# A change to a kernel

A Trainium2 kernel in raw Bass. Each change is traced through the code before it is run; then its result is given, and at the end why.

## The inputs

The reference program's inputs, by name, type and shape:

~~~text
L0_attn_hidden_states: float32 [4, 512, 512]
L0_attn_q_weight: float32 [512, 512]
L0_attn_q_scale: float32 [512]
L0_attn_k_weight: float32 [128, 512]
L0_attn_k_scale: float32 [128]
L0_attn_v_weight: float32 [128, 512]
L0_attn_v_scale: float32 [128]
L0_attn_o_weight: float32 [512, 512]
L0_attn_o_scale: float32 [512]
L0_ffn_w1: float32 [1792, 512]
L0_ffn_mean_w1: float32 [1792, 512]
L0_ffn_w2: float32 [512, 1792]
L0_ffn_mean_w2: float32 [512, 1792]
L0_ffn_w3: float32 [1792, 512]
L0_ffn_mean_w3: float32 [1792, 512]
~~~

## The kernel

This version passes the check below. Parts that the changes do not touch are left out, as marked.

~~~python
import numpy as np
import concourse.bass as bass
from concourse import mybir
from contextlib import ExitStack
FP32 = mybir.dt.float32
FP32R = mybir.dt.float32r
BF16 = mybir.dt.bfloat16
I32 = mybir.dt.int32
I8 = mybir.dt.int8
ALU = mybir.AluOpType
ACT = mybir.ActivationFunctionType
AX = mybir.AxisListType
P = 128
BATCH, SEQ, HID = 4, 512, 512
HEADS, KV_HEADS = 32, 8
HEAD_DIM = HID // HEADS
REP = HEADS // KV_HEADS
GROUPS = BATCH * KV_HEADS
INTER = 1792
KT = HID // P
# ... lines 21 to 27 stand in the diff
FLT_MAX = float(np.finfo(np.float32).max)
GUARD = 1e6
SHIFT_MAX = 3e38
ROWS = 3 * HEAD_DIM
# ... lines 32 to 34 left out
RING3 = (4, 5, 7)
ITEMS = (KTILE, QT, VTILE, QT + 1, QT + 2, QT + 3)
# ... lines 37 to 55 stand in the diff
def positive(eng, sem, value):
    if not isinstance(value, int) or value > 0:
        eng.wait_ge(sem, value)
# ... lines 59 to 65 stand in the diff
    def link(self, ins):
        ins.then_inc(self.sem, 1)
        self.k += 1
        self.eng.wait_ge(self.sem, self.base + self.k)
# ... lines 70 to 75 left out
def decoder_layer(nc, x, q_w, q_s, k_w, k_s, v_w, v_s, o_w, o_s, w1, m1, w2, m2, w3, m3, out):
# ... lines 77 to 79 left out
    def sems(name, n):
        return [sem(f"{name}{i}") for i in range(n)]
    def region(scope):
        return lambda name, shape, dt=FP32: scope.enter_context(nc.sbuf_tensor(name, shape, dt))
# ... lines 84 to 91 left out
    half = keep("minus_half", [P, NT])
    ones = keep("ones", [P, P])
    signs_o = keep("signs_o", [P, KT, HID], FP32R)
    fac_row = keep("fac_row", [P, 2, KT, P])
    sums = keep("sums", [P, P])
    dtot = keep("dtot", [P, 3])
# ... lines 98 to 105 stand in the diff
    q_slot = [mid(f"q_slot{s}", [P, 2, SEQ], FP32R) for s in range(4)]
    k_slot = [mid(f"k_slot{s}", [P, SEQ], FP32R) for s in range(4)]
    v_slot = [mid(f"v_slot{s}", [P, TT, 32]) for s in range(V_SLOTS)]
    nmx = [mid(f"nmx{s}", [P, REP * TT]) for s in range(2)]
    shift = [mid(f"shift{s}", [REP * TT, 2, P], FP32R) for s in range(2)]
    u_sb = [mid(f"u_sb{s}", [P, SEQ]) for s in range(2)]
    with ExitStack() as scope:
        sb = region(scope)
# ... lines 114 to 120 stand in the diff
        signs = sb("signs_qkv", [P, KT, BIT_IN], FP32R)
        scl = sb("scl", [P, WTILES])
        wstat = sb("wstat", [P, 6, WTILES])
# ... lines 124 to 155 left out
    with ExitStack() as scope:
        sb = region(scope)
        sb("below_sgn", [P, 2144])
        sgn = sb("sgn", [P, IT, 3, HID], I8)
    with ExitStack() as scope:
# ... lines 161 to 164 left out
        res = sb("res", [P, TT, HID])
    psum = ctx.enter_context(nc.psum_tensor("psum", [P, 8, 512], FP32))
# ... lines 167 to 173 stand in the diff
    wstat_ok = sem("wstat_ok")
    oscale_ok = sem("oscale_ok")
    sgn_ok = sem("sgn_ok")
    sgnT_ok = sem("sgnT_ok")
    signs_ok = sem("signs_ok")
# ... lines 179 to 187 left out
    xl_ok = sem("xl_ok")
# ... lines 189 to 194 left out
    yg_ok = sem("yg_ok")
    qh_ok = sem("qh_ok")
    ql_ok = sem("ql_ok")
    part_out = sems("part_out", Q_RING)
    vT_mm = sem("vT_mm")
    v_ok = sem("v_ok")
    slot_in = sems("slot_in", 4)
    slot_init = sem("slot_init")
    first_in = sem("first_in")
# ... lines 204 to 209 left out
    shift_in = sems("shift_in", 4)
    t_mm = sem("t_mm")
    exp_ok = sem("exp_ok")
# ... lines 213 to 219 stand in the diff
    sums_in = sem("sums_in")
    rec_out = sem("rec_out")
# ... lines 222 to 244 left out
    m_in = sems("m_in", RING)
# ... lines 246 to 257 left out
    hl_ok = sem("hl_ok")
    d_mm = sem("d_mm")
# ... lines 260 to 270 stand in the diff
    LAST_G = GROUPS - 1
# ... lines 272 to 282 stand in the diff
        return (6, 7, 6, 7)[n] if isinstance(b, int) else (6, 7, GATE, UP)[n]
    block = ctx.enter_context(nc.Block())
    SLOT_LOADS = 4 * 16
    STORES = 3 * 16
    def loaded(g):
        return SLOT_LOADS * (g // 4 + 1) + (FIRST_LOADS - SLOT_LOADS if g % 4 == 0 else 0)
    def stored(b, i):
        return STORES * ((5 * b + i) // Q_RING + 1)
    def first_heads(eng, part, jj, done):
        src = (q_hi, q_hi, q_lo)[part][1]
        for h in range(2):
# ... lines 294 to 304 stand in the diff
                          q_dram[g, 2 * h:2 * h + 2].rearrange("j r t -> r j t")).then_inc(done, 16)
            eng.dma_start(k_slot[s][HALF * h:HALF * h + ROWS].bitcast(FP32), k_dram[g]).then_inc(done, 16)
    def beside(g, kt):
        b, at = g // KV_HEADS + 1, 4 * (g % KV_HEADS) + kt
        if b == BATCH:
            return ("project", PROJECT_AT.index(at)) if at in PROJECT_AT else None
        at -= LATER[b]
        if XT_AT <= at < XT_AT + KT:
            return "xT", b, at - XT_AT
# ... lines 314 to 321 left out
        for kt in range(TT):
# ... lines 323 to 333 left out
    def ring_free(eng, user):
# ... lines 335 to 338 left out
        if kind == "max":
            eng.wait_ge(sh_lo, which[0] + 1)
        elif kind == "score":
            eng.wait_ge(exp_ok, score_number(*which) + 1)
        elif kind == "xT":
            eng.wait_ge(xe_ok, 4 * (which[0] - 1) + which[1] + 1)
        elif kind == "item" and which[2] == 0:
            eng.wait_ge(y0_ok, NI * (which[0] - 1) + which[1] + 1)
        elif kind == "item":
            eng.wait_ge(yq_ok, NI * which[0] + which[1] + 1)
        elif kind == "project":
            eng.wait_ge(oy_ok, which[0] + 1)
        else:
            eng.wait_ge(v_ok, which[0] + 1)
    @block.sync
    def _(sp):
        def load_tokens(b, t0, tiles):
            sp.dma_start(xn[:, t0:t0 + tiles, :], x[b].rearrange("(t p) c -> p t c", p=P)[:, t0:t0 + tiles, :]
                         ).then_inc(x_in[b], 16)
        def store_item(b, i):
# ... lines 359 to 365 stand in the diff
                return q_dram[g:g + 2, :, r:r + HEAD_DIM, :].rearrange("g j d t -> (g j) d t")
            sp.wait_ge(qh_ok, c + 1)
            sp.dma_start(place((0, HEAD_DIM)[i == 0]), hi).then_inc(part_out[c % Q_RING], 16)
            sp.dma_start(place((HEAD_DIM, 2 * HEAD_DIM)[i == 0]), hi).then_inc(part_out[c % Q_RING], 16)
            sp.wait_ge(ql_ok, c + 1)
            sp.dma_start(place((2 * HEAD_DIM, 0)[i == 0]), lo).then_inc(part_out[c % Q_RING], 16)
        def group_stored(g):
# ... lines 373 to 391 stand in the diff
        def load_shift(g, s):
            for part, ready in enumerate((sh_hi, sh_lo)):
                r = ROWS + part
                sp.wait_ge(ready, g + 1)
                sp.dma_start(q_slot[s][r:P:HALF].bitcast(FP32).rearrange("h j (t c) -> h (j t) c", c=P),
                             shift[s % 2][:, part, :].bitcast(FP32)).then_inc(shift_in[s], 16)
        def store_values(g, s):
            sp.wait_ge(u_ok, g + 1)
            sp.dma_start(u_dram.rearrange("b k r c t -> (b k r c) t")[bass.ds(P * g, P)], u_sb[s % 2][:]
                         ).then_inc(u_out[s % 2], 16)
# ... lines 402 to 412 stand in the diff
                sp.dma_start(sums[2 * REP * TT * k:2 * REP * TT * (k + 1)],
                             u_dram[bass.ds(b, 1), k, :, HEAD_DIM, :].rearrange("o r (q t) -> (o r) q t", q=TT)
                             ).then_inc(sums_in, 16)
        def load_residual(b, t0, tiles):
            sp.dma_start(x1[:, t0:t0 + tiles, :], x[bass.ds(b, 1)].rearrange("o (t p) c -> (o p) t c", p=P)[:, t0:t0 + tiles, :]
                         ).then_inc(x_again, 16)
        def load_weighted(b, kt):
            sp.dma_start(an[:, kt, :], u_dram[bass.ds(b, 1), kt].rearrange("o r c t -> (o r) c t")[:, 0:HEAD_DIM, :]
# ... lines 421 to 426 left out
        def store_reciprocals(b):
            sp.wait_ge(rec_ok, b + 1)
            settle(sp)
            sp.dma_start(rec_dram[bass.ds(b, 1)].rearrange("o h (q t) -> (o h q) t", q=TT), sums[:]).then_inc(rec_out, 16)
        def spread_reciprocals(b, kt):
            heads = rec_dram[bass.ds(b, 1), 2 * REP * kt:2 * REP * (kt + 1), :].rearrange("o h t -> (o h) t")
            sp.dma_start(al[:, kt, :].bitcast(FP32), heads.unsqueeze(1).to_broadcast([2 * REP, HEAD_DIM, SEQ])
                         ).then_inc(an_in, 16)
        def load_reciprocals(b):
            store_reciprocals(b)
            sp.wait_ge(rec_out, 16 * (b + 1))
# ... lines 438 to 451 stand in the diff
            if g < LAST_G:
                load_shift(g + 1, (s + 1) % 4)
            if g + 3 < GROUPS:
                positive(sp, t_mm, 16 * g)
                group_stored(g + 3)
                load_group(sp, g + 3, (s + 3) % 4, slot_in[(s + 3) % 4])
            if g > 0:
# ... lines 459 to 479 stand in the diff
                    sp.wait_ge(u_out[p], 16 * KV_HEADS // 2)
                load_sums(0)
            if b == BATCH - 2 and at == SLICES - 4:
                store_reciprocals(0)
                sp.wait_ge(v_ok, BATCH)
# ... lines 485 to 488 left out
            if b == BATCH - 1 and at == 0:
# ... lines 490 to 493 left out
            if b == BATCH - 1 and at == 4:
                for kt in range(1, KT):
                    spread_reciprocals(0, kt)
# ... lines 497 to 506 stand in the diff
        store_values(LAST_G, 3)
        def store_residual(b):
            sp.wait_ge(x1_ok, 4 * (b + 1))
            settle(sp)
            sp.dma_start(x1_dram[bass.ds(4 * b, 4)].rearrange("t p c -> p t c"), x1[:]).then_inc(x1_out, 16)
        for e in range(RING, IT):
            sp.wait_ge(wT_mm, 3 * (e - RING + 1))
            load_tile(e, stage[e % RING], (m1, m3, m2), m_in[e % RING])
        store_residual(0)
        for p in range(2):
            sp.wait_ge(u_out[p], 16 * GROUPS // 2)
        def finish_batch(b):
# ... lines 519 to 521 left out
            sp.dma_start(res[:], x1_dram[bass.ds(4 * b, TT)].rearrange("t p c -> p t c")).then_inc(res_in, 16)
# ... lines 523 to 547 left out
    def _(pool):
# ... lines 549 to 552 left out
        pool.wait_ge(const_ok, 2)
        nc.gpsimd.tensor_copy(ident16[:], ident[:]).then_inc(const_ok, 1)
# ... lines 555 to 561 stand in the diff
            pool.wait_ge(stat_ch, 9 * (b + 1))
            c = slice(TT * b, TT * (b + 1))
            nc.gpsimd.tensor_tensor(rstd[:, c], ve[:, c], half[:, c], ALU.pow).then_inc(rstd_ok, 1)
        token_factor(0)
        pool.wait_ge(rstd_ok, 1)
        for s in range(4):
            for h in range(2):
                nc.gpsimd.memset(k_slot[s][HALF * h + 32:HALF * h + HALF].bitcast(FP32), 1.0).then_inc(slot_init, 1)
        pool.wait_ge(slot_init, 8)
        for s in range(V_SLOTS):
            nc.gpsimd.memset(v_slot[s][:, :, HEAD_DIM:], 1.0).then_inc(slot_init, 1)
        def fill_values(g):
            nc.gpsimd.tensor_copy(v_slot[g % V_SLOTS][:, :, 0:HEAD_DIM], v_sb[:, g, :, :]).then_inc(vs_ok, 1)
        def norm_tokens(b, t):
            n = TT * b + t
            if t == 0:
                token_factor(b)
                pool.wait_ge(rstd_ok, b + 1)
            nc.gpsimd.tensor_scalar(xn[:, t, :], xn[:, t, :], mv[:, n, 0:1], rstd[:, n:n + 1],
                                    ALU.subtract, ALU.mult).then_inc(xn_ok, 1)
        pool.wait_ge(slot_init, 8 + V_SLOTS)
        def split_tokens(b, kt):
# ... lines 584 to 590 left out
            nc.gpsimd.tensor_tensor(lo, raw, hi.bitcast(FP32), ALU.subtract).then_inc(xl_ok, 1)
        def guard_item(b, i):
# ... lines 593 to 597 left out
            else:
                pool.wait_ge(ql_ok, 5 * b + (-1, 0, 1, 2, None, 3)[i])
            nc.gpsimd.tensor_scalar(alt, y, GUARD, -GUARD, ALU.min, ALU.max).then_inc(mask_ok, 1)
            nc.gpsimd.tensor_scalar(mask, y, wstat[:, 4, m:m + 1], 0.0, ALU.mult, ALU.is_equal).then_inc(mask_ok, 1)
        def split_item(b, i):
            c, n = 5 * b + STORED.index(i), NI * b + i
            pool.wait_ge(yg_ok, n + 1)
            if c >= Q_RING:
                pool.wait_ge(part_out[c % Q_RING], STORES * (c // Q_RING))
            if Q_RING <= c < Q_RING + 2:
                pool.wait_ge(slot_in[0], FIRST_LOADS)
                pool.wait_ge(first_in, FIRST_POOL)
            nc.gpsimd.tensor_copy(q_hi[c % Q_RING][:], g_alt[n % 2][:]).then_inc(qh_ok, 1)
# ... lines 611 to 638 stand in the diff
            nc.gpsimd.tensor_tensor(an[:, kt, :], an[:, kt, :], al[:, kt, :].bitcast(FP32), ALU.mult).then_inc(aT_ok, 1)
        def lo_attended_here(kt):
            pool.wait_ge(ah_ok, kt + 1)
            nc.gpsimd.tensor_tensor(al[:, kt, :], an[:, kt, :], ah[:, kt, :].bitcast(FP32), ALU.subtract).then_inc(al_ok, 1)
# ... lines 643 to 657 left out
        def pool_slice(g, kt):
            b, at = g // KV_HEADS, 4 * (g % KV_HEADS) + kt
            if 4 * g + kt == 3:
                split_item(0, 5)
            if kt == 3 and g + 2 < GROUPS:
                positive(pool, pv_mm, 4 * g)
                if (g + 2) % KV_HEADS == 0:
                    pool.wait_ge(v_ok, (g + 2) // KV_HEADS + 1)
# ... lines 666 to 668 left out
            if b + 1 < BATCH:
                now = at - LATER[b + 1]
# ... lines 671 to 692 left out
        def norm_factor(b):
            pool.wait_ge(ve2_ok, b + 1)
            nc.gpsimd.tensor_tensor(rstd2[:], ve2[:], half[:, 0:TT], ALU.pow).then_inc(rstd2_ok, 1)
# ... lines 696 to 713 left out
    def _(act):
        act.nop(nofuse=True).then_inc(silu_ok, CREDIT)
        def load_weight(src, t0, tiles, done):
            act.dma_start(w_nat[:, t0:t0 + tiles, :], src.rearrange("(t p) c -> p t c", p=P)).then_inc(done, 16)
        load_weight(k_w, KTILE, 1, w_in[0])
        load_weight(v_w, VTILE, 1, w_in[0])
        def magnitude(m):
            nc.scalar.activation(w_sgn[:, m, :], w_nat[:, m, :], ACT.Abs, accum_out=wstat[:, 0, m:m + 1]).then_inc(abs_ok, 1)
        def sign_tile(m):
            nc.scalar.activation(w_sgn[:, m, :], w_nat[:, m, :], ACT.Sign, scale=wstat[:, 2, m:m + 1]).then_inc(sgn_ok, 1)
        def signs_out(m):
            n = SIGN_ORDER.index(m)
            act.wait_ge(sgnT_ok, n + 1)
            dst = signs[:, :, m * P:(m + 1) * P] if m < OT else signs_o[:, :, (m - OT) * P:(m - OT + 1) * P]
            src = BANK[SIGN_BANK[n % 2]].bitcast(BF16)[:, 0:HID].rearrange("p (t c) -> p t c", c=P)
            nc.scalar.activation(dst, src, ACT.Copy).then_inc(signs_ok, 1)
        def scale_item(b, i, bank, half=None):
            n = NI * b + i
            c = slice(0, SEQ) if half is None else slice(HSEQ * half, HSEQ * (half + 1))
            if half == 0:
                act.wait_ge(q0_mm, NI * (b - 1) + i + 1)
            else:
                act.wait_ge(q_mm, n + 1)
            positive(act, yg_ok, n + 1 - Y_RING)
            nc.scalar.activation(yq[n % 2][:, c], BANK[bank][:, c], ACT.Copy, scale=wstat[:, 3, ITEMS[i]:ITEMS[i] + 1]
                                 ).then_inc(y0_ok if half == 0 else yq_ok, 1)
        def hi_item(i):
            act.wait_ge(yg_ok, i + 1)
            nc.scalar.activation(q_hi[STORED.index(i)][:], g_alt[i % 2][:], ACT.Copy).then_inc(qh_ok, 1)
        def values_out(b, bank):
            act.wait_ge(vT_mm, b + 1)
            nc.scalar.activation(v_sb[:, KV_HEADS * b:KV_HEADS * (b + 1), :, :],
                                 BANK[bank].rearrange("p (t h d) -> p h t d", t=TT, d=HEAD_DIM), ACT.Copy).then_inc(v_ok, 1)
# ... lines 747 to 790 stand in the diff
            nc.scalar.activation(fac_row[:, a, :, :].rearrange("p t c -> p (t c)"), BANK[FAC_BANK[a]], ACT.Copy).then_inc(fac_ok, 1)
        scale_item(0, 5, 5)
        def beside_out(user):
            kind, b, *which = user
            bank = ring_bank(user)
            if kind == "xT":
                kt = which[0]
                act.wait_ge(xT_ok, 4 * b + kt + 1)
                nc.scalar.activation(xn[:, :, kt * P:(kt + 1) * P], BANK[bank].rearrange("p (t c) -> p t c", c=P),
# ... lines 800 to 812 left out
        def act_slice(g, kt):
            for j in J_ORDER:
# ... lines 815 to 819 left out
                nc.scalar.activation(probs[kt][:, j, :], BANK[ring_bank(("score", g, kt, j))], ACT.Exp,
                                     scale=HEAD_DIM ** -0.5).then_inc(exp_ok, 1)
            if kt == 0 and g > 0:
                copy_u(g - 1)
            k = 4 * g + kt - SLICES * (BATCH - 1) - ATTENDED_AT - 1
            if 0 <= k < KT:
                hi_attended(0, k)
            for e in range(IT):
# ... lines 828 to 836 stand in the diff
            if g >= 2:
                act.wait_ge(u_out[g % 2], 16 * (g // 2))
            nc.scalar.activation(u_sb[g % 2][:], BANK[6], ACT.Copy).then_inc(u_ok, 1)
        for g in range(GROUPS):
# ... lines 841 to 843 left out
        def weights_out(e):
            for k, dst in enumerate((w1T, w3T, w2T)):
                act.wait_ge(wT_mm, 3 * e + k + 1)
                nc.scalar.activation(dst[:, e, :], BANK[3 * (e % 2) + k], ACT.Copy).then_inc(wT_ok, 1)
        for p in range(2):
            act.wait_ge(u_out[p], 16 * GROUPS // 2)
# ... lines 850 to 888 left out
    def _(dve):
# ... lines 890 to 894 left out
        def token_stats(b, t):
            if b == 0:
                dve.wait_ge(x0_in[t], 16)
            elif t == 0:
                dve.wait_ge(x_in[b], 32)
            v.bn_stats(stats[:, TT * b + t, :], xn[:, t, :]).then_inc(stat_ch, 1)
        def token_means(b):
# ... lines 902 to 905 left out
            c = slice(TT * b, TT * (b + 1))
            v.tensor_scalar(ve[:, c], mv[:, c, 1], EPS, None, ALU.add).then_inc(stat_ch, 1)
# ... lines 908 to 914 stand in the diff
            chain.link(v.tensor_tensor(wstat[:, 5, c], wstat[:, 1, c], scl[:, c], ALU.mult))
            chain.link(v.tensor_scalar(wstat[:, 0, c], wstat[:, 5, c], 0.0, 0.0, ALU.mult, ALU.is_equal))
            v.tensor_scalar(wstat[:, 4, c], wstat[:, 0, c], -1.0, 1.0, ALU.mult, ALU.add)
            v.tensor_scalar(wstat[:, 3, c], wstat[:, 5, c], -FLT_MAX, FLT_MAX, ALU.max, ALU.min).then_inc(oscale_ok, 1)
        for t in range(TT):
            token_stats(0, t)
        token_means(0)
        weight_scales(0)
# ... lines 923 to 931 stand in the diff
            if n < 3:
                dve.wait_ge(mask0_ok, 2 * n + 2)
# ... lines 934 to 937 left out
        def guard(i):
            y, alt, mask, m = yq[i % 2][:], g_alt[i % 2][:], g_mask[i % 2][:], ITEMS[i]
            dve.wait_ge(yq_ok, i + 1)
            if i >= 2:
                dve.wait_ge(ql_ok, 1)
            v.tensor_scalar(alt, y, GUARD, -GUARD, ALU.min, ALU.max).then_inc(mask0_ok, 1)
            v.tensor_scalar(mask, y, wstat[:, 4, m:m + 1], 0.0, ALU.mult, ALU.is_equal).then_inc(mask0_ok, 1)
            select_item(0, i)
        def lo_item(i):
            c = STORED.index(i)
            dve.wait_ge(qh_ok, c + 1)
            v.tensor_tensor(q_lo[c % Q_RING][:], g_alt[i % 2][:], q_hi[c % Q_RING][:].bitcast(FP32), ALU.subtract).then_inc(ql_ok, 1)
        for kt in range(KT):
# ... lines 951 to 963 stand in the diff
            pair = psum[:, 2 * jj:2 * jj + 2, :]
            column = nmx[g % 2][:].rearrange("p (h j t) -> p h j t", h=2, j=2)[:, :, jj, q]
            v.tensor_reduce(column, pair, AX.X, ALU.max, negate=True).then_inc(s_max, 1)
        def split_shift(g):
# ... lines 968 to 970 left out
            src = BANK[ring_bank(("max", g))][0:REP * TT, 0:P]
            v.tensor_scalar(shift[g % 2][:, 0, :], src, -SHIFT_MAX, SHIFT_MAX, ALU.max, ALU.min).then_inc(sh_hi, 1)
            dve.wait_ge(sh_hi, g + 1)
            v.scalar_tensor_tensor(shift[g % 2][:, 1, :], src, -SHIFT_MAX, shift[g % 2][:, 0, :].bitcast(FP32),
                                   ALU.max, ALU.subtract).then_inc(sh_lo, 1)
# ... lines 976 to 982 left out
        def lo_attended(b, kt):
            dve.wait_ge(ah_ok, 4 * b + kt + 1)
            v.tensor_tensor(al[:, kt, :], an[:, kt, :], ah[:, kt, :].bitcast(FP32), ALU.subtract).then_inc(al_ok, 1)
# ... lines 986 to 990 left out
        def scale_output(b, t, bank):
            dve.wait_ge(o_mm, 4 * b + t + 1)
            v.tensor_tensor(oy[:], BANK[bank], row[0], ALU.mult).then_inc(oy_ok, 1)
# ... lines 994 to 1016 left out
        def output_stats(t):
            dve.wait_ge(x1_ok, t + 1)
            c_chain.link(v.bn_stats(st2[:, t, :], x1[:, t, :]))
# ... lines 1020 to 1023 left out
        def second_norm(b, chain):
            settle(dve)
            for t in range(TT):
                last = v.bn_aggr(mv2[:, t, :], st2[:, t, :])
# ... lines 1028 to 1031 left out
            for t in range(TT):
                v.tensor_scalar(an[:, t, :], x1[:, t, :], mv2[:, t, 0:1], rstd2[:, t:t + 1],
                                ALU.subtract, ALU.mult).then_inc(xn2_ok, 1)
        per_batch = TT * 5 + 1
        c_chain = Chain(dve, c_ch)
        def weight_totals():
            dve.wait_ge(facc_ok, 3 * IT)
            v.tensor_reduce(dtot[:], dsum[:], AX.X, ALU.add).then_inc(dtot_ok, 1)
        def weight_means():
            dve.wait_ge(ctot_mm, 1)
            v.tensor_scalar(coeff[:], BANK[MEAN_BANK][:, 0:3], 1.0 / (INTER * HID), None, ALU.mult).then_inc(coeff_ok, 1)
        def dve_slice(g, kt):
            b, at = g // KV_HEADS, 4 * (g % KV_HEADS) + kt
            n = 8 * g + 2 * kt + S_AHEAD
            if b == BATCH - 1 and at - 1 in PROJECT_AT:
                t = PROJECT_AT.index(at - 1)
                if t == 0:
                    dve.wait_ge(fac_ok, 2)
                scale_output(0, t, ring_bank(("project", t)))
            for a in range(2):
# ... lines 1052 to 1061 stand in the diff
                        if at - LATER[b + 1] == ITEM_AT[i] + PRED_LAG:
                            select_item(b + 1, i)
# ... lines 1064 to 1067 left out
            if b == BATCH - 2 and at == INVERT_AT:
                invert_sums(0)
            if b == BATCH - 1:
                if at - 2 in PROJECT_AT:
                    select_output(PROJECT_AT.index(at - 2))
                if at - 4 in PROJECT_AT:
                    output_stats(PROJECT_AT.index(at - 4))
            if 4 * g + kt == TOTALS_SLICE:
                weight_totals()
            if 4 * g + kt == COEFF_SLICE:
# ... lines 1078 to 1094 stand in the diff
        for e in range(IT):
            slot = e % RING
            dve.wait_ge(m_in[slot], 48 * (e // RING + 1))
            for k in range(3):
                v.scalar_tensor_tensor(stage[slot][:, k, :], sgn[:, e, k, :], coeff[:, k:k + 1], stage[slot][:, k, :],
# ... lines 1100 to 1104 left out
        def lo_gate_up(done, src, parity):
            for k, w in enumerate((w1T, w3T)):
                dve.wait_ge(wh_ok, done + k + 1)
                v.tensor_tensor(wl[parity][:, k, :], w[:, bass.ds(src, 1), :].rearrange("p o c -> p (o c)"),
                                wh[parity][:, k, :].bitcast(FP32), ALU.subtract).then_inc(wl_ok, 1)
        def dve_tile(b, e, src, nxt, p):
# ... lines 1111 to 1115 left out
            v.tensor_tensor(hl[p][:], gate[:], hh[p][:].bitcast(FP32), ALU.subtract).then_inc(hl_ok, 1)
            dve.wait_ge(dh_ok, n + 1)
            v.tensor_tensor(dl[p][:], w2T[:, bass.ds(src, 1), :].rearrange("p o c -> p (o c)"),
                            dh[p][:].bitcast(FP32), ALU.subtract).then_inc(dl_ok, 1)
# ... lines 1120 to 1153 left out
    def _(pe):
# ... lines 1155 to 1157 left out
        def transpose_signs(m):
            n = SIGN_ORDER.index(m)
            pe.wait_ge(sgn_ok, n + 1)
            positive(pe, signs_ok, n - 1)
            for kt in range(KT):
                last = tr(BANK[SIGN_BANK[n % 2]].bitcast(BF16)[:, kt * P:(kt + 1) * P], w_sgn[:, m, kt * P:(kt + 1) * P], ident16[:])
            last.then_inc(sgnT_ok, 1)
        def transpose_tokens(b, kt, bank):
# ... lines 1166 to 1176 stand in the diff
        def transpose_values_in(b, bank):
            n = NI * b + VALUES
            pe.wait_ge(yg_ok, n + 1)
            for t in range(TT):
                last = tr(BANK[bank][:, t * P:(t + 1) * P], g_alt[n % 2][:, t * P:(t + 1) * P], ident[:])
            last.then_inc(vT_mm, 1)
        def first_item(i):
            positive(pe, yq_ok, i - 1)
# ... lines 1185 to 1191 stand in the diff
            for kt in range(KT):
# ... lines 1193 to 1215 stand in the diff
                    last = tr(BANK[FAC_BANK[a]][:, t * P:(t + 1) * P], wstat[:, 3 + a, OT + t:OT + t + 1].to_broadcast([P, P]), ident[:])
                last.then_inc(fac_mm, 1)
        def beside_in(user):
# ... lines 1219 to 1227 left out
            elif kind == "item":
                if which[0] == 0:
                    pe.wait_ge(xl_ok, KT * (b + 1))
# ... lines 1231 to 1233 left out
        def scores(nn):
            g, q, jj = nn // 8, nn % 8 // 2, nn % 2
            s = g % 4
            if nn % 8 == 0:
                pe.wait_ge(slot_in[s], loaded(g))
                if g == 0:
                    pe.wait_ge(first_in, FIRST_POOL)
            positive(pe, s_max, nn - 1)
            for h in (1, 0):
                rows = slice(HALF * h, HALF * h + ROWS)
                last = mm(BANK[2 * jj + h], q_slot[s][rows, jj, q * P:(q + 1) * P], k_slot[s][rows, :], start=True, stop=True)
            last.then_inc(s_mm, 1)
# ... lines 1246 to 1249 left out
        def shifted_scores(g, kt, j):
# ... lines 1251 to 1254 left out
            h, jj = divmod(j, 2)
# ... lines 1256 to 1258 left out
        def weigh_values(g, kt):
# ... lines 1260 to 1263 left out
            for j in range(REP):
                last = mm(psum[32 * j:32 * j + 32, 6, :], v_slot[g % V_SLOTS][:, kt, :], probs[kt][:, j, :],
                          start=(kt == 0), stop=(kt == TT - 1))
            last.then_inc(pv_mm, 1)
        def project(b, t, bank):
# ... lines 1269 to 1273 left out
            for kt in range(KT):
                mm(BANK[bank], ah[:, kt, t * P:(t + 1) * P], signs_o[:, kt, :], start=(kt == 0), stop=False)
                last = mm(BANK[bank], al[:, kt, t * P:(t + 1) * P], signs_o[:, kt, :],
                          start=False, stop=(kt == KT - 1))
            last.then_inc(o_mm, 1)
        def transpose_norm(b, kt):
# ... lines 1280 to 1287 left out
            for t in range(TT):
                last = tr(BANK[norm_bank(b, kt)][:, t * P:(t + 1) * P], an[:, t, kt * P:(kt + 1) * P], ident[:])
            last.then_inc(x2T_mm, 1)
        def pe_slice(g, kt):
# ... lines 1292 to 1304 left out
            elif g > 0:
# ... lines 1306 to 1308 left out
            if 4 * g + kt == MEANS_SLICE:
                pe.wait_ge(dtot_ok, 1)
                pe.wait_ge(s_max, S_USES)
# ... lines 1312 to 1330 stand in the diff
        for g in range(GROUPS):
            for kt in range(TT):
                pe_slice(g, kt)
        weigh_values(LAST_G, TT - 1)
        pe.wait_ge(u_ok, GROUPS)
        for e in range(IT):
            for k in range(3):
# ... lines 1338 to 1342 left out
                for t in range(TT):
                    last = tr(BANK[3 * (e % 2) + k][:, t * P:(t + 1) * P], stage[e % RING][:, k, t * P:(t + 1) * P], ident[:])
                last.then_inc(wT_mm, 1)
# ... lines 1346 to 1354 left out
        def gate_up(n, p, start=None):
            for k, (bank, used, done) in enumerate(((GATE, silu_ok, g_mm), (UP, h_ok, u_mm))):
                pe.wait_ge(wl_ok, 2 * n + k + 1)
                pe.wait_ge(used, CREDIT + n)
                for kt in range(KT):
                    c = slice(kt * P, (kt + 1) * P)
                    last = three(BANK[bank], wh[p][:, k, c], wl[p][:, k, c], fxh[:, kt, :], fxl[:, kt, :],
                                 kt == 0, kt == KT - 1)
                last.then_inc(done, 1)
        def down(n, p, first, final):
            pe.wait_ge(dl_ok, n + 1)
            pe.wait_ge(hl_ok, CREDIT + n + 1)
            for t in range(TT):
                c = slice(t * P, (t + 1) * P)
                last = three(BANK[DOWN + t], hh[p][:, c], hl[p][:, c], dh[p][:], dl[p][:], first, final)
            last.then_inc(d_mm, 1)
# ... lines 1371 to 1399 left out
def kernel(**inputs):
# ... lines 1401 to 1406 left out
    for name in _INS:
        a = _np.ascontiguousarray(inputs[name])
        arrays[f"in_{name}_dram"] = a
        args.append(nc.dram_tensor(f"in_{name}_dram", a.shape, _mybir.dt.from_np(a.dtype), kind="ExternalInput").ap())
    for i, (shape, dtype) in enumerate(_OUTS):
        dt = _mybir.dt.from_np(_np.dtype(dtype))
        args.append(nc.dram_tensor(f"out_{i}_dram", shape, dt, kind="ExternalOutput").ap())
# ... lines 1414 to 1416 left out
~~~

## The check

Each version is built for the chip and then run in the instruction-level simulator with its race detector on. The run must end, and the outputs must be finite and agree with the reference within bounds. A version can fail by a data race, a semaphore race, a deadlock, NaN or inf, wrong values, a read of memory that it has not written, or a refusal by the build. The simulator fills memory that was never written with NaN and refuses most reads of bytes that still belong to an earlier tile.

## Change 1, to the kernel above

~~~diff
--- before.py
+++ after.py
@@ -21,7 +21,7 @@
 TT = SEQ // P
 NT = BATCH * TT
 IT = INTER // P
-QT, KTILE, VTILE, OT = 0, 4, 5, 6
+KTILE, VTILE, QT, OT = 0, 1, 2, 6
 WTILES = 10
 BIT_IN = 768
 EPS = 1e-5
@@ -37,19 +37,19 @@
 VALUES = ITEMS.index(VTILE)
 STORED = tuple(i for i in range(len(ITEMS)) if i != VALUES)
 SLICES = KV_HEADS * TT
-LATER = (None, 3, 0, 0)
-XT_AT, SPLIT_AT, STATS_AT, AGGR_AT = 0, 1, 14, 18
-NORM_AT = (24, 26, 28, 30)
+LATER = (None, 2, 0, 0)
+XT_AT, SPLIT_AT, STATS_AT, AGGR_AT = 0, 1, 18, 22
+NORM_AT = (24, 25, 27, 28)
 ITEM_AT = tuple(5 + 3 * i for i in range(len(ITEMS)))
 GUARD_LAG, PRED_LAG = 2, 4
 VT_AT = 16
 STORE_AT = (8, 12, 16, 20, 24)
 TOKENS_AT = (4, 8)
-SELECT_AT = (2, 7)
-INVERT_AT, ATTENDED_AT = 27, 9
-PROJECT_AT = (22, 24, 26, 28)
+SELECT_AT = (6, 11)
+INVERT_AT, ATTENDED_AT = 27, 12
+PROJECT_AT = (20, 22, 24, 26)
 HSEQ = SEQ // 2
-DIFF_AT = tuple(range(5, 112, 8))
+DIFF_AT = tuple(range(8, 113, 8))
 SIGN_LAG = 2
 Q_RING = 3
 V_SLOTS = 3
@@ -59,7 +59,7 @@
 def settle(eng):
     eng.nop(nofuse=True)
 Y_RING = 2
-RING = 4
+RING, RING_HERE = 5, 4
 class Chain:
     def __init__(self, eng, sem):
         self.eng, self.sem, self.base, self.k, self.saved = eng, sem, 0, 0, 0
@@ -98,8 +98,7 @@
     coeff = keep("coeff", [P, 3])
     until_c = ExitStack()
     mid = region(until_c)
-    stage = [mid(f"stage{p}", [P, 3, HID]) for p in range(RING)]
-    wn, mn = stage[0::2], stage[1::2]
+    stage = [mid(f"stage{p}", [P, 3, HID]) for p in range(RING_HERE)]
     v_sb = mid("v_sb", [P, GROUPS, TT, HEAD_DIM])
     dsum = mid("dsum", [P, 3, IT])
     yq = [mid(f"yq{s}", [P, SEQ]) for s in range(Y_RING)]
@@ -114,7 +113,8 @@
         w_nat = sb("w_nat", [P, WTILES, HID])
         w_sgn = sb("w_sgn", [P, WTILES, HID], BF16)
     probs = [mid(f"probs{s}", [P, REP, SEQ]) for s in range(TT)]
-    mid("below_late", [P, 1280])
+    stage.append(mid("stage4", [P, 3, HID]))
+    wn, mn = stage[0::2], stage[1::2]
     with ExitStack() as scope:
         sb = region(scope)
         xn = sb("xn", [P, TT, HID])
@@ -167,7 +167,7 @@
     BANK = [psum[:, i, :] for i in range(8)]
     x0_in = sems("x0_in", TT)
     x_in = sems("x_in", BATCH)
-    w_in = sems("w_in", 3)
+    w_in = sems("w_in", 4)
     scl_in = sem("scl_in")
     const_ok = sem("const_ok")
     abs_ok = sem("abs_ok")
@@ -213,7 +213,7 @@
     pv_mm = sem("pv_mm")
     u_ok = sem("u_ok")
     u_out = sems("u_out", 2)
-    fw_in = sems("fw_in", 2)
+    fw_in = sems("fw_in", 3)
     fd_ok = sem("fd_ok")
     fsgn_ok = sem("fsgn_ok")
     facc_ok = sem("facc_ok")
@@ -260,11 +260,11 @@
     res_in = sem("res_in")
     res_ok = sem("res_ok")
     out_done = sem("out_done")
-    WEIGHT_SETS = ((KTILE, 2), (QT, 4), (OT, 4))
+    WEIGHT_SETS = ((KTILE, 3), (QT + 1, 3), (OT, 4))
     SIGN_ORDER = (KTILE, VTILE, QT, QT + 1, QT + 2, QT + 3, OT, OT + 1, OT + 2, OT + 3)
     SIGN_BANK = (6, 7)
     FAC_BANK = (6, 7)
-    FIRST_LOADS, FIRST_POOL = 8 * 16, 10 * 16
+    FIRST_LOADS, FIRST_POOL = 12 * 16, 6 * 16
     VT_BANK = 6
     WARM = 40
     NI = len(ITEMS)
@@ -272,11 +272,10 @@
     GATE, UP, DOWN = 0, 1, 2
     NORM_STEP = KT + TT
     LAG = 4
-    MT = KTILE + 2
     CREDIT = 4
     S_AHEAD = 14
     S_USES = GROUPS * 8
-    TOTALS_SLICE, MEANS_SLICE, COEFF_SLICE = 119, 120, 121
+    TOTALS_SLICE, MEANS_SLICE, COEFF_SLICE = 121, 122, 123
     NORM_TILES = (1, 2)
     MEAN_BANK = 0
     def norm_bank(b, n):
@@ -294,11 +293,11 @@
             r = HALF * h + HEAD_DIM * part
             eng.dma_start(q_slot[0][r:r + HEAD_DIM, jj, :].bitcast(FP32),
                           src[HEAD_DIM * (2 * h + jj):HEAD_DIM * (2 * h + jj + 1)].bitcast(FP32)).then_inc(done, 16)
-    def first_keys(eng, part):
+    def first_keys(eng, part, done):
         src = (q_lo, q_hi, q_hi)[part][0]
         for h in range(2):
             r = HALF * h + HEAD_DIM * part
-            eng.dma_start(k_slot[0][r:r + HEAD_DIM, :].bitcast(FP32), src[0:HEAD_DIM].bitcast(FP32)).then_inc(first_in, 16)
+            eng.dma_start(k_slot[0][r:r + HEAD_DIM, :].bitcast(FP32), src[0:HEAD_DIM].bitcast(FP32)).then_inc(done, 16)
     def load_group(eng, g, s, done):
         for h in range(2):
             eng.dma_start(q_slot[s][HALF * h:HALF * h + ROWS].bitcast(FP32),
@@ -359,7 +358,7 @@
             c = 5 * b + i
             m = ITEMS[STORED[i]]
             hi, lo = q_hi[c % Q_RING][:].bitcast(FP32), q_lo[c % Q_RING][:].bitcast(FP32)
-            g = KV_HEADS * b + 2 * m
+            g = KV_HEADS * b + 2 * (m - QT)
             def place(r):
                 if i == 0:
                     return k_dram[KV_HEADS * b:KV_HEADS * (b + 1), r:r + HEAD_DIM, :]
@@ -373,19 +372,40 @@
             b, m = g // KV_HEADS, g % KV_HEADS // 2
             for i in (0, 1 + m):
                 sp.wait_ge(part_out[(5 * b + i) % Q_RING], stored(b, i))
+        def load_tile(e, dst, sources, done):
+            for k in range(2):
+                sp.dma_start(dst[:, k, :], sources[k][bass.ds(e * P, P), :]).then_inc(done, 16)
+            sp.dma_start(dst[:, 2, :].rearrange("p (t c) -> p t c", c=P),
+                         sources[2][:, bass.ds(e * P, P)].rearrange("(t p) c -> p t c", p=P)).then_inc(done, 16)
+        def load_difference(e, part):
+            if part == 0:
+                if e >= 3:
+                    sp.wait_ge(facc_ok, 3 * (e - 2))
+                    sp.wait_ge(fsgn_ok, 3 * (e - 2))
+                load_tile(e, wn[e % 3], (w1, w3, w2), fw_in[e % 3])
+            else:
+                if e >= 2:
+                    sp.wait_ge(fd_ok, 3 * (e - 1))
+                load_tile(e, mn[e % 2], (m1, m3, m2), fw_in[e % 3])
         for t in range(TT):
             sp.dma_start(xn[:, t, :], x[0, t * P:(t + 1) * P, :]).then_inc(x0_in[t], 16)
-        sp.dma_start(w_nat[:, QT:QT + 4, :], q_w.rearrange("(t p) c -> p t c", p=P)).then_inc(w_in[1], 16)
+        sp.dma_start(w_nat[:, QT, :], q_w[0:P, :]).then_inc(w_in[1], 16)
+        sp.dma_start(w_nat[:, QT + 1:QT + 4, :], q_w.rearrange("(t p) c -> p t c", p=P)[:, 1:, :]).then_inc(w_in[2], 16)
         sp.wait_ge(xT_ok, KT)
         for t0 in range(0, TT, 2):
             load_tokens(1, t0, 2)
-        sp.dma_start(w_nat[:, OT:, :], o_w.rearrange("(t p) c -> p t c", p=P)).then_inc(w_in[2], 16)
+        sp.dma_start(w_nat[:, OT:, :], o_w.rearrange("(t p) c -> p t c", p=P)).then_inc(w_in[3], 16)
         sp.wait_ge(slot_init, 8 + V_SLOTS)
+        sp.wait_ge(qh_ok, 1)
+        first_keys(sp, 1, slot_in[0])
+        first_keys(sp, 2, slot_in[0])
         sp.wait_ge(qh_ok, 2)
         for part in range(2):
             first_heads(sp, part, 0, slot_in[0])
         store_item(0, 0)
         store_item(0, 1)
+        load_difference(0, 0)
+        load_difference(0, 1)
         group_stored(1)
         load_group(sp, 1, 1, slot_in[1])
         store_item(0, 2)
@@ -402,11 +422,6 @@
         load_shift(0, 0)
         group_stored(2)
         load_group(sp, 2, 2, slot_in[2])
-        def load_tile(e, dst, sources, done):
-            for k in range(2):
-                sp.dma_start(dst[:, k, :], sources[k][bass.ds(e * P, P), :]).then_inc(done, 16)
-            sp.dma_start(dst[:, 2, :].rearrange("p (t c) -> p t c", c=P),
-                         sources[2][:, bass.ds(e * P, P)].rearrange("(t p) c -> p t c", p=P)).then_inc(done, 16)
         def load_sums(b):
             settle(sp)
             for k in range(KT):
@@ -438,14 +453,6 @@
             settle(sp)
             for kt in range(KT):
                 spread_reciprocals(b, kt)
-        def load_difference(e, part):
-            if part == 0:
-                if e >= 2:
-                    sp.wait_ge(facc_ok, 3 * (e - 1))
-                    sp.wait_ge(fsgn_ok, 3 * (e - 1))
-                load_tile(e, wn[e % 2], (w1, w3, w2), fw_in[e % 2])
-            else:
-                load_tile(e, mn[e % 2], (m1, m3, m2), fw_in[e % 2])
         def sp_group(g):
             b, at = divmod(4 * g, SLICES)
             s = g % 4
@@ -459,21 +466,19 @@
                 store_values(g - 1, s + 3)
             if g < 2:
                 store_item(0, 3 + g)
+            later = 4 if b == 0 else 0
             if b + 1 < BATCH:
                 for i in range(5):
-                    if at == STORE_AT[i] + (LATER[b + 1] + 3) // 4 * 4:
+                    if at == STORE_AT[i] + later:
                         store_item(b + 1, i)
-            if b + 2 < BATCH and at == TOKENS_AT[0] + (LATER[b + 1] + 3) // 4 * 4:
+            if b + 2 < BATCH and at == TOKENS_AT[0] + later:
                 sp.wait_ge(xl_ok, KT * (b + 2))
                 load_tokens(b + 2, 0, 2)
-            if b + 2 < BATCH and at == TOKENS_AT[1] + (LATER[b + 1] + 3) // 4 * 4:
+            if b + 2 < BATCH and at == TOKENS_AT[1] + later:
                 load_tokens(b + 2, 2, 2)
-            if g == 0:
-                load_difference(0, 0)
-                load_difference(0, 1)
-            elif g % 2 == 1 and g // 2 + 1 < IT:
+            if g % 2 == 1 and g // 2 + 1 < IT:
                 load_difference(g // 2 + 1, 0)
-            elif g % 2 == 0 and g // 2 < IT:
+            elif 0 < g // 2 < IT and g % 2 == 0:
                 load_difference(g // 2, 1)
             if b == BATCH - 2 and at == SLICES - 12:
                 for p in range(2):
@@ -497,10 +502,14 @@
             if b == BATCH - 1 and at == 8:
                 for t0 in range(0, TT, 2):
                     load_residual(0, t0, 2)
-            if g >= GROUPS - 4:
-                e = g - GROUPS + 4
-                sp.wait_ge(facc_ok, 3 * (IT - 1 + e // 2))
-                sp.wait_ge(fsgn_ok, 3 * (IT - 1 + e // 2))
+            if g >= GROUPS - RING:
+                e = (4, 1, 0, 3, 2)[g - GROUPS + RING]
+                last = (IT - 3, IT - 2, IT - 2, IT - 1, IT - 1)[g - GROUPS + RING]
+                if e in (1, 3):
+                    sp.wait_ge(fd_ok, 3 * (last + 1))
+                else:
+                    sp.wait_ge(facc_ok, 3 * (last + 1))
+                    sp.wait_ge(fsgn_ok, 3 * (last + 1))
                 load_tile(e, stage[e], (m1, m3, m2), m_in[e])
         for g in range(GROUPS):
             sp_group(g)
@@ -555,7 +564,7 @@
         nc.gpsimd.memset(half[:], -0.5).then_inc(const_ok, 1)
         nc.gpsimd.memset(ones[:], 1.0).then_inc(const_ok, 1)
         pool.wait_ge(const_ok, 5)
-        for src, t0, tiles in ((q_s, QT, 4), (k_s, KTILE, 1), (v_s, VTILE, 1), (o_s, OT, 4)):
+        for src, t0, tiles in ((k_s, KTILE, 1), (q_s, QT, 4), (v_s, VTILE, 1), (o_s, OT, 4)):
             nc.gpsimd.dma_start(scl[:, t0:t0 + tiles], src.rearrange("(t p) -> p t", p=P),
                                 allow_slow_non_contiguous=True).then_inc(scl_in, 16)
         def token_factor(b):
@@ -611,28 +620,28 @@
             pool.wait_ge(qh_ok, c + 1)
             nc.gpsimd.tensor_tensor(q_lo[c % Q_RING][:], g_alt[n % 2][:], q_hi[c % Q_RING][:].bitcast(FP32), ALU.subtract
                                     ).then_inc(ql_ok, 1)
-        pool.wait_ge(qh_ok, 1)
-        first_keys(nc.gpsimd, 1)
-        first_keys(nc.gpsimd, 2)
         pool.wait_ge(ql_ok, 1)
-        first_keys(nc.gpsimd, 0)
+        first_keys(nc.gpsimd, 0, first_in)
         pool.wait_ge(qh_ok, 2)
-        for part in range(2):
-            first_heads(nc.gpsimd, part, 1, first_in)
+        first_heads(nc.gpsimd, 1, 1, first_in)
+        pool.wait_ge(ql_ok, 2)
+        first_heads(nc.gpsimd, 2, 1, first_in)
+        for t in range(2):
+            norm_tokens(1, t)
         guard_item(0, 3)
+        norm_tokens(1, 2)
+        split_item(0, 3)
         pool.wait_ge(v_ok, 1)
         fill_values(0)
         fill_values(1)
-        split_item(0, 3)
+        norm_tokens(1, 3)
         guard_item(0, 4)
         split_item(0, 4)
-        for t in range(TT):
-            norm_tokens(1, t)
         guard_item(0, 5)
         def difference(e, k):
             if k == 0:
-                pool.wait_ge(fw_in[e % 2], 96 * (e // 2 + 1))
-            nc.gpsimd.tensor_tensor(wn[e % 2][:, k, :], wn[e % 2][:, k, :], mn[e % 2][:, k, :], ALU.subtract).then_inc(fd_ok, 1)
+                pool.wait_ge(fw_in[e % 3], 96 * (e // 3 + 1))
+            nc.gpsimd.tensor_tensor(wn[e % 3][:, k, :], wn[e % 3][:, k, :], mn[e % 2][:, k, :], ALU.subtract).then_inc(fd_ok, 1)
         def attended_here(kt):
             if kt == 0:
                 pool.wait_ge(an_in, 128)
@@ -747,44 +756,46 @@
         act.wait_ge(w_in[0], 32)
         for m in (KTILE, VTILE):
             magnitude(m)
+        act.wait_ge(w_in[1], 16)
+        magnitude(QT)
         act.wait_ge(wstat_ok, 1)
-        for m in (KTILE, VTILE):
+        for m in (KTILE, VTILE, QT):
             sign_tile(m)
-        act.wait_ge(w_in[1], 16)
-        for m in range(QT, QT + 4):
-            magnitude(m)
-        for m in (KTILE, VTILE):
+        for m in (KTILE, VTILE, QT):
             signs_out(m)
-        act.wait_ge(wstat_ok, 2)
-        sign_tile(QT)
         for kt in range(KT):
             act.wait_ge(xT_ok, kt + 1)
             nc.scalar.activation(xh[:, kt, :], BANK[kt], ACT.Copy).then_inc(xh_ok, 1)
-        signs_out(QT)
         act.wait_ge(oscale_ok, 1)
         scale_item(0, 0, 4)
-        sign_tile(QT + 1)
+        act.wait_ge(w_in[2], 16)
+        magnitude(QT + 1)
+        magnitude(QT + 2)
         scale_item(0, 1, 5)
         hi_item(0)
-        sign_tile(QT + 2)
+        magnitude(QT + 3)
         hi_item(1)
+        act.wait_ge(qh_ok, 2)
+        first_heads(act, 0, 1, slot_in[0])
         act.wait_ge(ql_ok, 2)
-        for jj in range(2):
-            first_heads(act, 2, jj, slot_in[0])
-        signs_out(QT + 1)
+        first_heads(act, 2, 0, slot_in[0])
         scale_item(0, 2, 4)
-        signs_out(QT + 2)
-        sign_tile(QT + 3)
-        signs_out(QT + 3)
+        act.wait_ge(wstat_ok, 2)
+        for m in (QT + 1, QT + 2, QT + 3):
+            sign_tile(m)
+        for m in (QT + 1, QT + 2, QT + 3):
+            signs_out(m)
+        act.wait_ge(w_in[3], 16)
+        for m in range(OT, WTILES):
+            magnitude(m)
+        act.wait_ge(oscale_ok, 2)
         scale_item(0, 3, 5)
         values_out(0, VT_BANK)
-        act.wait_ge(w_in[2], 16)
-        for m in range(OT, WTILES):
-            magnitude(m)
-        scale_item(0, 4, 4)
         act.wait_ge(wstat_ok, 3)
         for m in range(OT, WTILES):
             sign_tile(m)
+        scale_item(0, 4, 4)
+        for m in range(OT, WTILES):
             signs_out(m)
         for a in range(2):
             act.wait_ge(fac_mm, a + 1)
@@ -828,9 +839,9 @@
                 k = 4 * g + kt - DIFF_AT[e] - SIGN_LAG
                 if 0 <= k < 3:
                     act.wait_ge(fd_ok, 3 * e + k + 1)
-                    nc.scalar.activation(sgn[:, e, k, :], wn[e % 2][:, k, :], ACT.Sign).then_inc(fsgn_ok, 1)
+                    nc.scalar.activation(sgn[:, e, k, :], wn[e % 3][:, k, :], ACT.Sign).then_inc(fsgn_ok, 1)
                 if 3 <= k < 6:
-                    nc.scalar.activation(mn[e % 2][:, k - 3, :], wn[e % 2][:, k - 3, :], ACT.Abs,
+                    nc.scalar.activation(wn[e % 3][:, k - 3, :], wn[e % 3][:, k - 3, :], ACT.Abs,
                                          accum_out=dsum[:, k - 3, e:e + 1]).then_inc(facc_ok, 1)
         def copy_u(g):
             act.wait_ge(pv_mm, 4 * g + 4)
@@ -908,7 +919,7 @@
         def weight_scales(n):
             t0, tiles = WEIGHT_SETS[n]
             c = slice(t0, t0 + tiles)
-            dve.wait_ge(abs_ok, (2, 6, 10)[n])
+            dve.wait_ge(abs_ok, (3, 6, 10)[n])
             chain.link(v.tensor_scalar(wstat[:, 1, c], wstat[:, 0, c], 1.0 / HID, 1e-8, ALU.mult, ALU.max))
             v.reciprocal(wstat[:, 2, c], wstat[:, 1, c]).then_inc(wstat_ok, 1)
         def output_scales(c):
@@ -923,9 +934,8 @@
         dve.wait_ge(rstd_ok, 1)
         for t in range(TT):
             v.tensor_scalar(xn[:, t, :], xn[:, t, :], mv[:, t, 0:1], rstd[:, t:t + 1], ALU.subtract, ALU.mult).then_inc(xn_ok, 1)
-        weight_scales(1)
         dve.wait_ge(scl_in, 64)
-        output_scales(slice(0, OT))
+        output_scales(slice(KTILE, QT + 1))
         dve.wait_ge(oscale_ok, 1)
         def select_item(b, i):
             n = NI * b + i
@@ -951,13 +961,14 @@
             dve.wait_ge(xh_ok, kt + 1)
             v.tensor_tensor(xl[:, kt, :], BANK[kt], xh[:, kt, :].bitcast(FP32), ALU.subtract).then_inc(xl_ok, 1)
         guard(0)
+        guard(1)
         lo_item(0)
-        guard(1)
         lo_item(1)
+        weight_scales(1)
+        output_scales(slice(QT + 1, OT))
         for t in range(TT):
             token_stats(1, t)
         token_means(1)
-        guard(2)
         def maxima(nn):
             g, q, jj = nn // 8, nn % 8 // 2, nn % 2
             dve.wait_ge(s_mm, nn + 1)
@@ -1052,10 +1063,9 @@
                 if n + a < S_USES:
                     maxima(n + a)
                 if a == 0 and b + 2 < BATCH:
-                    now = at - LATER[b + 1]
-                    if STATS_AT <= now < STATS_AT + TT:
-                        token_stats(b + 2, now - STATS_AT)
-                    if now == AGGR_AT:
+                    if STATS_AT <= at < STATS_AT + TT:
+                        token_stats(b + 2, at - STATS_AT)
+                    if at == AGGR_AT:
                         token_means(b + 2)
                 if a == 0 and b + 1 < BATCH:
                     for i in range(NI):
@@ -1078,17 +1088,18 @@
                 weight_means()
         for nn in range(S_AHEAD):
             maxima(nn)
+            if nn == 1:
+                guard(2)
             if nn in SELECT_AT:
                 select_item(0, 3 + SELECT_AT.index(nn))
             if nn == 5:
                 weight_scales(2)
                 output_scales(slice(OT, WTILES))
-            if nn == 8:
+            if nn == 9:
                 split_shift(0)
         for g in range(GROUPS):
             for kt in range(TT):
                 dve_slice(g, kt)
-        output_stats(TT - 1)
         second_norm(0, c_chain)
         dve.wait_ge(coeff_ok, 1)
         dve.wait_ge(fsgn_ok, 3 * IT)
@@ -1166,11 +1177,13 @@
             for t in range(TT):
                 last = tr(BANK[bank][:, t * P:(t + 1) * P], xn[:, t, kt * P:(kt + 1) * P], ident[:])
             last.then_inc(xT_ok, 1)
-        def project_item(b, i, bank, half=None):
+        def project_item(b, i, bank, half=None, first=False):
             m = ITEMS[i]
             w = slice(m * P, (m + 1) * P)
             c = slice(0, SEQ) if half is None else slice(HSEQ * half, HSEQ * (half + 1))
             for kt in range(KT):
+                if first:
+                    pe.wait_ge(xl_ok, kt + 1)
                 mm(BANK[bank][:, c], signs[:, kt, w], xh[:, kt, c], start=(kt == 0), stop=False)
                 last = mm(BANK[bank][:, c], signs[:, kt, w], xl[:, kt, c], start=False, stop=(kt == KT - 1))
             last.then_inc(q0_mm if half == 0 else q_mm, 1)
@@ -1185,7 +1198,7 @@
             project_item(0, i, 4 + i % 2)
         for _ in range(WARM):
             tr(BANK[5][:, 0:P], ident[:], ident[:])
-        for m in (KTILE, VTILE):
+        for m in (KTILE, VTILE, QT):
             transpose_signs(m)
         for t in range(TT):
             pe.wait_ge(xn_ok, t + 1)
@@ -1193,23 +1206,14 @@
                 last = tr(BANK[kt][:, t * P:(t + 1) * P], xn[:, t, kt * P:(kt + 1) * P], ident[:])
                 if t == TT - 1:
                     last.then_inc(xT_ok, 1)
-        transpose_signs(QT)
-        pe.wait_ge(signs_ok, 1)
-        for kt in range(KT):
-            pe.wait_ge(xl_ok, kt + 1)
-        first_item(0)
         pe.wait_ge(signs_ok, 3)
+        project_item(0, 0, 4, first=True)
         first_item(1)
         first_item(2)
-        transpose_signs(QT + 1)
-        transpose_signs(QT + 2)
-        pe.wait_ge(signs_ok, 4)
-        first_item(3)
-        def output_signs():
-            pe.wait_ge(v_ok, 1)
-            for m in range(OT, WTILES):
-                transpose_signs(m)
-            pe.wait_ge(oscale_ok, 2)
+        for m in (QT + 1, QT + 2, QT + 3):
+            transpose_signs(m)
+        def output_factors():
+            pe.wait_ge(oscale_ok, 3)
             pe.wait_ge(signs_ok, WTILES)
             for a in range(2):
                 for t in range(KT):
@@ -1312,19 +1316,22 @@
                 mm(BANK[MEAN_BANK][:, 0:3], ones[:], dtot[:], start=True, stop=True).then_inc(ctot_mm, 1)
         for nn in range(S_AHEAD):
             scores(nn)
-            if nn == 1:
-                transpose_signs(QT + 3)
-                pe.wait_ge(signs_ok, 5)
+            if nn == 2:
+                pe.wait_ge(signs_ok, OT)
+                first_item(3)
+            if nn == 4:
                 transpose_values_in(0, VT_BANK)
-            if nn == 3:
-                pe.wait_ge(signs_ok, OT)
+            if nn == 6:
                 first_item(4)
-            if nn == 6:
-                output_signs()
-            if nn == 8:
+            if 7 <= nn < 11:
+                pe.wait_ge(v_ok, 1)
+                transpose_signs(OT + nn - 7)
+            if nn == 9:
                 pe.wait_ge(yq_ok, 5)
                 transpose_maxima(0)
-            if nn == 9:
+            if nn == 11:
+                output_factors()
+            if nn == 12:
                 first_item(5)
         pe.wait_ge(fac_ok, 2)
         pe.wait_ge(yq_ok, NI)
~~~

### Trace

1. Hunks in order.
 - Tile indices become KTILE=0, VTILE=1, QT=2, OT=6.
 - The schedule constants LATER, STATS_AT, NORM_AT, SELECT_AT, PROJECT_AT, ATTENDED_AT and DIFF_AT move.
 - RING goes 4 to 5 with RING_HERE=4. `stage4` replaces the `below_late` pad, so `wn` has 3 buffers and `mn` 2.
 - `w_in` grows to 4 semaphores and `fw_in` to 3. WEIGHT_SETS, FIRST_LOADS, FIRST_POOL and the slice numbers change; MT goes.
 - `first_keys` takes `done`, and `store_item` uses `m - QT`.
 - SP: difference loads start early with new waits, q_w is split in two, parts 1 and 2 of the first keys move to SP, and the last ring loads change.
 - Pool: new order of keys, heads, norms and splits, with `fw_in[e % 3]`.
 - ACT: new prologue order, and Abs runs in place on `wn`.
 - DVE: scales, guards and stats move, and the trailing `output_stats` goes.
 - PE: sign transposes are spread over the score loop, and `output_factors` waits for 3.

2. Space. `w_nat` takes 20480 bytes and `w_sgn` 10240, 30720 in all, and their scope is closed. `probs` takes 4 x 8192 = 32768 bytes over it, so `stage4` starts beyond both. The pad was 5120 bytes and `stage4` is 6144, so later buffers move up 1024. The total and the late layout stand in left-out lines and cannot be formed.

3. Does the weight numbering agree? The sets are columns 0-2, 3-5 and 6-9. ACT makes 3, then 3, then 4 magnitudes, and DVE waits `(3, 6, 10)[n]`. Items 0, 1 and 2 use tiles 0, 2 and 1, all under `oscale_ok` 1. Item 3 uses tile 3, and ACT has `act.wait_ge(oscale_ok, 2)` in front of it. `output_factors` reads tiles 6-9 after 3. `store_item` gives m-QT = 0..3 for the query tiles; the K branch does not use g. `w_in[1]` covers tile 2, `w_in[2]` tiles 3-5 and `w_in[3]` tiles 6-9, each waited for before its magnitude.

4. Are the first-load counts right? On `slot_in[0]`: SP keys parts 1 and 2 give 4 DMAs, SP heads parts 0 and 1 of jj 0 give 4, and ACT heads (0,1) and (2,0) give 4. That is 12 x 16. On `first_in`: keys part 0, heads (1,1) and (2,1) make 6 x 16. All six head pairs and three key parts appear once. Hi sources follow `qh_ok` 1 or 2, lo sources `ql_ok` 1 or 2. The SP keys overwrite memset rows 32-47 of each half only after `sp.wait_ge(slot_init, 8 + V_SLOTS)`. PE waits `loaded(0)` = 64+128 = 192, the full total, so no subset of increments can meet it. For g=4 the value is 128+128 = 256, which is 192+64.

5. Prologue on PE, for banks. Sign transposes n=0,1,2 use banks 6, 7, 6; n=2 waits `signs_ok` 1. Item 0 uses bank 4 after `signs_ok` 3 and per-kt `xl_ok`. Item 1 uses bank 5, and item 2 bank 4 after `yq_ok` 1. Transposes n=3,4,5 wait `signs_ok` 2, 3, 4. ACT computes all three signs and then copies them, so n=5 is fed by `signs_out(QT+1)` and `signs_out(VTILE)`/QT before it. Scores(0) writes banks 0 and 1 after `xl_ok` 4, which follows the xh reads.

6. The score loop.
 - nn=2: `signs_ok` 6, item 3 in bank 5 after `yq_ok` 2.
 - nn=4: values in bank 6, whose last reader is counted in `signs_ok` 6; it needs `yg_ok` 3, from `guard(2)` after `maxima(1)`.
 - nn=6: item 4 in bank 4 after `yq_ok` 3.
 - nn=7..10: n=6..9 after `v_ok` 1, with `signs_ok` 5..8.
 - nn=9: the maxima transpose after `yq_ok` 5.
 - nn=11: factors in banks 6 and 7 after `signs_ok` 10.
 - nn=12: item 5 in bank 5 after `yq_ok` 4.
 
 Each bank's reader is counted before its reuse.

7. Is there a cycle? ACT's `wstat_ok` 2 needs DVE `weight_scales(1)`, which needs `abs_ok` 6; the sixth magnitude lies before ACT waits `ql_ok` 2. ACT's `wstat_ok` 3 needs `maxima(5)`, hence scores(5), which follow only `yg_ok` 3 on PE. The OT magnitudes need `w_in[3]`, issued by SP after `xT_ok` 4. At nn=6 DVE wants the masks of item 3: Pool has them once ACT's scale of item 3 ends, and that needs q_mm 4 from nn=2. Pool's two norms before it need `stat_ch` 18, which DVE gives before `maxima(0)`. At nn=11 DVE wants item 4: Pool needs `v_ok` 1 and item 3's split, then `yq_ok` 5 from q_mm 5 at nn=6. PE's scores(11) need `s_max` 10, not the select at 11. Signs n=8 need `signs_ok` 7, from ACT after its scale of item 4, already projected. No cycle closes.

8. Are guard buffers reused too soon, with `guard(1)` now before `lo_item(0)`? It writes `g_alt[1]`; item 0 lies in `g_alt[0]`. `guard(2)` waits `ql_ok` 1, and Pool's item 3 waits `ql_ok` 2. The ring slot for c=3 waits `part_out[0]`, 192 and 96. That is enough.

9. Difference ring. Tile e uses `wn[e%3]` and `mn[e%2]`. For e=3, at g=5, part 0 waits `facc_ok` and `fsgn_ok` 3, so tile 0 is finished. Part 1 at g=6 waits `fd_ok` 6, tile 1. For e=7, part 0 waits 15 (tile 4) and part 1 waits 18 (tile 5). For e=13, the waits are 33 (tile 10) at g=25 and 36 (tile 11) at g=26. The Pool wait for e=13 is 96*5 on `fw_in[1]`, loads of tiles 1, 4, 7, 10, 13. Tile 0 loads once, before the loop; `0 < g // 2` avoids a repeat. ACT's Sign on a part runs three slices before Abs overwrites it, with ACT's `t_mm` waits in between on scores that PE issues after waiting `exp_ok` of exps later than that Sign, and Abs in place is elementwise. `mn` has no ACT writer any more, so `fd_ok` alone frees it.

10. Handover to phase C at g=27..31: stage 4 is `wn[2]`, last tile 11; stage 1 is `mn[0]`, last 12; stage 0 is `wn[0]`, last 12; stage 3 is `mn[1]`, last 13; stage 2 is `wn[1]`, last 13. The tuples agree. DIFF_AT ends at 112, so the last Abs is at slice 119, before TOTALS_SLICE 121 and SP's g=31. Later loads wait `wT_mm` 3*(e-4), which frees tile e-5; DVE's 48*(e//5+1) agrees.

11. Late slices. Maxima number 255 comes at DVE slice 120, ahead of MEANS_SLICE 122. PROJECT_AT ends at 26, so `at - 4` reaches it at 30 and the last `output_stats` runs inside the loop; the removed call would have been a fifth. Stats at 18-21 and means at 22 precede the norms at 24, which also wait `stat_ch`. Tokens for batch 2 load at 8 and 12 after `xl_ok` 8, from splits due at slices 3-6. Group 8 loads at g=5, after items 0 and 1 are stored at g=3 and g=4.

12. Weighing. No fault is found in the printed lines. The riskiest new access is SP's reload of `wn[e % 3]` and of `stage[1]` and `stage[3]`, closed by the `facc_ok`, `fsgn_ok` and `fd_ok` waits. What remains open is the unseen layout above `stage4` and the total, with 1 KiB of growth. The forecast is a pass.

Verdict before the run: it passes the check (chance of passing: 80 in 100).

### Result

The version passed the check. It also gave the right result on a Trainium2 chip.

## Why change 1 passed

A near version failed with a data race:

~~~text
RaceCondition: Single-core race (core 0)
READ(q_hi1) without proper synchronization with prior op WRITE(q_hi1) which is Activation instruction #22, but this READ is only synchronized with Activation instructions through #19. The current op is SDMA packets on HWDGE queue of Activation (qActDynamicHW) engines 0,1,2,3,4,5,6,7,8,9,10,11,12,13,14,15 (#2 on engine 0).
Prior Instruction I-1587 : ACT Activation wait:S[yg_ok]>=2 out=[dt.float32r@q_hi1_set:[[512, 128], [1, 512]]] in=[dt.float32@g_alt1_set:[[512, 128], [1, 512]], 0, 1, 0] func=ActivationFunctionType.Copy  update:S[qh_ok]++1
[cut]
~~~

From that version to this one:

~~~diff
--- before.py
+++ after.py
@@ -776,4 +776,5 @@
         magnitude(QT + 3)
         hi_item(1)
+        act.wait_ge(qh_ok, 2)
         first_heads(act, 0, 1, slot_in[0])
         act.wait_ge(ql_ok, 2)
~~~

The easiest place to break is the new `first_heads(act, 0, 1, slot_in[0])` on ACT's queue. For part 0 the source is `q_hi[1]`, and `hi_item(1)`, an Activation issued just before on the same engine, writes it. Issue order does not help: the PSUM skill page says the sequencer only waits for prior instructions to be dispatched, not completed. The DMA reads SBUF by itself, so it needs the writer's semaphore.

`act.wait_ge(qh_ok, 2)` supplies it. `hi_item(0)` and `hi_item(1)` each raise `qh_ok` by 1, so 2 means that both writes have completed.

The near version lacks that line alone. Its message names READ(q_hi1) by packets on qActDynamicHW against WRITE(q_hi1) by Activation #22, I-1587. That instruction waits `yg_ok` >= 2 and raises `qh_ok`, which fits `hi_item(1)`. The read was ordered only through #19. The next wait, `act.wait_ge(ql_ok, 2)`, comes after these DMAs.

In the kernel before the change, Pool issued this part, after `pool.wait_ge(qh_ok, 2)`, and ACT's own `first_heads` calls stood after `act.wait_ge(ql_ok, 2)`.

The near version on a chip: not run.

The trace in hindsight. The forecast was right. Step 4 touches the deciding place with "Hi sources follow `qh_ok` 1 or 2", which is true, but it never asks whether ACT's own queue order would have been enough, and the closing step ranks the stage reloads as riskiest instead.

Step 7 is false in "scores(5), which follow only `yg_ok` 3 on PE". They also follow `slot_in[0]` 192, `first_in` 96, `signs_ok` 6, `yq_ok` 2 and `s_max` 4. None of those needs anything that ACT does after its `wstat_ok` 3 wait, so the conclusion stands.

The pass settles step 2's open doubt: the layout with 1 KiB more fits. Step 7's claim on when Pool has item 3's masks rested partly on left-out lines of `guard_item`.

To carry over. When a change moves a DMA onto the queue of the engine that computes its source, check for a wait on the producer's completion semaphore before the DMA, since order on that queue is not completion.
